# A change to a kernel

A Trainium2 kernel in Tile for eight cores. Each change is traced through the code before it is run; then its result is given, and at the end why.

## The inputs

From the reference program:

~~~python
kernel_name = 'mk_prb_d2_jaxref_r8_69645a'
~~~

The reference program's inputs, by name, type and shape, before any split over the cores:

~~~text
L0_attn_x: bfloat16 [4, 256, 512]
L0_attn_Wq: bfloat16 [512, 512]
L0_attn_Wk: bfloat16 [128, 512]
L0_attn_Wv: bfloat16 [128, 512]
L0_attn_Wo: bfloat16 [512, 512]
L0_ffn_W1: bfloat16 [512, 2048]
L0_ffn_fc1_bias: bfloat16 [2048]
L0_ffn_W2: bfloat16 [2048, 512]
L0_ffn_fc2_bias: bfloat16 [512]
L1_attn_w_qkv: bfloat16 [768, 512]
L1_attn_b_qkv: bfloat16 [768]
L1_attn_w_dense: bfloat16 [512, 512]
L1_attn_b_dense: bfloat16 [512]
L1_ffn_w12: bfloat16 [1024, 512]
L1_ffn_b12: bfloat16 [1024]
L1_ffn_w3: bfloat16 [512, 512]
L1_ffn_b3: bfloat16 [512]
~~~

## The kernel

This version passes the check below.

~~~python
import numpy as np
import ml_dtypes
import concourse.bass as bass
from concourse import mybir
from concourse.libnrt import PhysicalAddress, get_dma_mask_from_physical, logical_to_physical_core_id
BF = mybir.dt.bfloat16
F32 = mybir.dt.float32
I32 = mybir.dt.int32
ACTF = mybir.ActivationFunctionType
ALU = mybir.AluOpType
AX = mybir.AxisListType
GROUPS = [list(range(8))]
NEG = -1e30
Q2_MAX, K2_MAX = 1024.0, 81.0
Q1_MAX, K1_SUM_MAX = 16.0, 324.0
def input_shard_spec():
    all8 = ("core_a", "core_b", "hbm")
    return {
        "L0_attn_x": (("core_a", "core_b"), None, None),
        "L0_attn_Wo": (all8, None),
        "L0_ffn_W1": (None, "hbm"),
        "L0_ffn_fc1_bias": ("hbm",),
        "L0_ffn_W2": ("hbm", None),
        "L1_attn_w_qkv": (all8, None),
        "L1_attn_w_dense": (all8, None),
        "L1_ffn_w12": (all8, None),
        "L1_ffn_w3": (all8, None),
    }
def _tables():
    bf = ml_dtypes.bfloat16
    ident = np.eye(128, dtype=np.float32)
    i = np.arange(128)
    m = np.where(i[:, None] >= i[None, :], 0.0, NEG).astype(np.float32)
    consts = np.concatenate([ident, m, m.T, m.T == 0], axis=1).astype(bf)
    inv = 1.0 / (1000000.0 ** (np.arange(0, 16, 2, dtype=np.float32) / 16))
    ang = np.outer(np.arange(256, dtype=np.float32), inv.astype(np.float32))
    emb = np.concatenate([ang, ang], axis=-1)
    sin = np.sin(emb)
    sin[:, 0:8] *= -1.0
    pen = np.where(np.arange(256) < 128, NEG, 0.0)[:, None]
    rope = np.concatenate([np.cos(emb), sin, pen, pen == 0], axis=1).astype(bf)
    return consts, rope
def kernel(tc, ins, outs):
    nc = tc.nc
    consts_np, rope_np = _tables()
    consts_d = nc.inline_tensor(consts_np, name="kconsts")
    rope_d = nc.inline_tensor(rope_np, name="krope")
    with (
        tc.sbuf_pool(name="sb", bufs=1) as sb,
        tc.sbuf_pool(name="wk", bufs=2) as wk,
        tc.psum_pool(name="big", bufs=2) as pbig,
        tc.psum_pool(name="sml", bufs=4) as psml,
        tc.manual_schedule(),
    ):
        _kernel(tc, nc, ins, outs, consts_d, rope_d, sb, wk, pbig, psml)
def _kernel(tc, nc, ins, outs, consts_d, rope_d, sb, wk, pbig, psml):
    V, A, G, PE = nc.vector, nc.scalar, nc.gpsimd, nc.tensor
    def PB(dt=F32, n=512):
        return pbig.tile([128, 2, n], dt, name="pb", tag="pb")
    def PS(dt=F32, n=512):
        return psml.tile([128, n], dt, name="ps", tag="ps")
    def PM(dt=BF, n=512):
        return PS(dt, n)
    def mm(out, lhsT, rhs, start, stop):
        return PE.matmul(out, lhsT=lhsT, rhs=rhs, start=start, stop=stop, skip_group_check=True)
    def T(name, shape, dt=BF):
        return sb.tile(shape, dt, name=name)
    A.preload_act_table_set("natural_log_exp_and_others")
    x_nat = T("x_nat", [128, 2, 512])
    consts = T("consts", [128, 128])
    wkv = T("wkv", [128, 2, 512])
    wq = T("wq", [128, 4, 512])
    x_d = ins["L0_attn_x"][:].rearrange("b t d -> (b t) d")
    nc.sync.dma_start(out=x_nat[:, 0, :], in_=x_d[0:128, :])
    nc.scalar.dma_start(out=x_nat[:, 1, :], in_=x_d[128:256, :])
    nc.sync.dma_start(out=consts[:], in_=consts_d[:, 0:128])
    nc.scalar.dma_start(out=wkv[:, 0, :], in_=ins["L0_attn_Wk"][:, :])
    nc.sync.dma_start(out=wkv[:, 1, :], in_=ins["L0_attn_Wv"][:, :])
    wo = T("wo", [64, 512])
    nc.sync.dma_start(out=wo[:], in_=ins["L0_attn_Wo"][:, :])
    w1qkv = T("w1qkv", [96, 512])
    nc.sync.dma_start(out=w1qkv[:], in_=ins["L1_attn_w_qkv"][:, :])
    nc.scalar.dma_start(out=wq[:], in_=ins["L0_attn_Wq"][:, :].rearrange("(c p) d -> p c d", p=128))
    zero = T("zero", [128, 512])
    V.memset(zero[:], 0.0)
    eps = T("eps", [128, 1], F32)
    V.memset(eps[:], 1e-5)
    ones = T("ones", [128, 128])
    V.memset(ones[:], 1.0)
    W1 = T("W1", [128, 4, 1024])
    def load_w1(c):
        nc.sync.dma_start(
            out=W1[:, :, c * 512:(c + 1) * 512],
            in_=ins["L0_ffn_W1"][:, c * 512:(c + 1) * 512].rearrange("(k p) f -> p k f", p=128))
    brow = T("brow", [8, 2, 128])
    nc.sync.dma_start(out=brow[:, 0, :], in_=ins["L0_ffn_fc1_bias"][:].rearrange("(t p) -> t p", p=128))
    load_w1(0)
    load_w1(1)
    w12 = T("w12", [128, 512])
    nc.sync.dma_start(out=w12[:], in_=ins["L1_ffn_w12"][:, :])
    w3 = T("w3", [64, 512])
    nc.sync.dma_start(out=w3[:], in_=ins["L1_ffn_w3"][:, :])
    wd = T("wd", [64, 512])
    nc.sync.dma_start(out=wd[:], in_=ins["L1_attn_w_dense"][:, :])
    W2 = T("W2", [128, 8, 512])
    nc.sync.dma_start(out=W2[:], in_=ins["L0_ffn_W2"][:, :].rearrange("(k p) f -> p k f", p=128))
    nc.sync.dma_start(out=brow[:, 1, :], in_=ins["L1_ffn_b12"][:].rearrange("(t p) -> t p", p=128))
    brs = T("brs", [128, 768])
    tris = T("tris", [128, 384])
    nc.sync.dma_start(out=tris[:], in_=consts_d[:, 128:512])
    pid = nc.partition_id()
    r = pid % 2
    peer = (pid // 2) * 2 + (1 - r)
    rope = T("rope", [128, 34])
    nc.sync.dma_start(out=rope[:], in_=rope_d[bass.ds(r * 128, 128), :])
    ident = consts[:, 0:128]
    tri = tris[:, 0:128]
    triT = tris[:, 128:256]
    keep = tris[:, 256:384]
    def warm(n):
        pw = PM(F32, 256)
        for _ in range(2 * n):
            mm(pw[:], zero[:, 0:128], zero[:, 0:256], True, True)
    warm(8)
    qn = [T(f"qn{l}", [128, 2, 544]) for l in range(2)]
    kn = [T(f"kn{l}", [128, 2, 2, 4, 32]) for l in range(2)]
    vas = [T(f"va{l}", [128, 2, 8, 48]) for l in range(2)]
    oms = [T(f"om{l}", [128, 2, 48]) for l in range(2)]
    def permute(dst, src):
        G.tensor_copy(dst[:].rearrange("p (s a g e) -> p s a g e", s=2, a=2, g=4),
                      src[:].rearrange("p (s g a e) -> p s a g e", s=2, a=2, g=4))
    wop = T("wop", [64, 512])
    wdp = T("wdp", [64, 512])
    send1 = T("send1", [128, 640])
    every1 = T("every1", [128, 8, 640])
    send2 = [T(f"send2{h}", [128, 512]) for h in range(2)]
    every2 = [T(f"every2{h}", [128, 8, 512]) for h in range(2)]
    for l in range(2):
        G.memset(kn[l][:], 0.0)
        G.memset(qn[l][:], 0.0)
        G.memset(vas[l][:], 0.0)
        G.memset(oms[l][:], 0.0)
        G.memset(oms[l][:, :, 16:32], 1.0)
        if l == 0:
            permute(wop, wo)
    w3h = T("w3h", [64, 512])
    G.tensor_scalar(w3h[:], w3[:], 0.5, None, ALU.mult)
    G.tensor_copy(wdp[:].rearrange("p (a i g e) -> p a i g e", a=4, i=2, g=2),
                  wd[:].rearrange("p (a g i e) -> p a i g e", a=4, i=2, g=2))
    bb = T("bb", [128, 3, 512])
    for j, nm in enumerate(["L0_ffn_fc2_bias", "L1_attn_b_dense", "L1_ffn_b3"]):
        nc.sync.dma_start(out=bb[:, j, :], in_=ins[nm][:].unsqueeze(0).to_broadcast([128, 512]))
    nc.sync.dma_start(out=brs[:], in_=ins["L1_attn_b_qkv"][:].unsqueeze(0).to_broadcast([128, 768]))
    def qslot(l, s):
        return qn[l][:, s, 0:512].rearrange("p (i g d) -> p i g d", i=4, g=4)
    def rsqrt_cols(var, out, std=None):
        lv = wk.tile([128, out.shape[1]], F32, name="lv")
        A.activation(lv[:], var, ACTF.Ln, bias=eps[:])
        A.activation(out, lv[:], ACTF.Exp, scale=-0.5)
        if std is not None:
            A.activation(std, lv[:], ACTF.Exp, scale=0.5)
    def allgather(dst, src):
        with tc.collective(replica_groups=GROUPS, shared_outs=[dst], sems=1) as cc:
            (recv,) = cc.sems
            inc = cc.remote_dma_broadcast_einops(dst, src, remote_sem=recv, repeat="R p f -> S p R f")
            cc.wait_inc(recv, inc, acquire=[dst])
    st = T("ln_st", [128, 2, 6], F32)
    mv = T("ln_mv", [128, 2, 2], F32)
    for t in range(2):
        V.bn_stats(st[:, t, :], x_nat[:, t, :])
    for t in range(2):
        V.bn_aggr(mv[:, t, :], st[:, t, :])
    rs = T("rs", [128, 2], F32)
    rsqrt_cols(mv[:, :, 1], rs[:])
    A.preload_act_table_set("gelu_apprx_tanh_and_others")
    xn = T("xn0", [128, 2, 512])
    for t in range(2):
        V.tensor_scalar(xn[:, t, :], x_nat[:, t, :], mv[:, t, 0:1], rs[:, t:t + 1], ALU.subtract, ALU.mult)
    wkvT = T("wkvT", [128, 4, 256])
    wqT = T("wqT", [128, 4, 512])
    wkv_ps = [PM(), PM()]
    for j in range(2):
        for k in range(4):
            PE.transpose(wkv_ps[j][:, k * 128:(k + 1) * 128], wkv[:, j, k * 128:(k + 1) * 128], ident)
    V.tensor_copy(wkvT[:, :, 0:128], wkv_ps[0][:].rearrange("p (k o) -> p k o", k=4))
    A.copy(wkvT[:, :, 128:256], wkv_ps[1][:].rearrange("p (k o) -> p k o", k=4))
    def prep1():
        pt = PS(BF, 640)
        for k in range(4):
            PE.transpose(pt[:, k * 160 + 64:k * 160 + 160], w1qkv[:, k * 128:(k + 1) * 128], ident[0:96, 0:96])
        for k in range(4):
            PE.transpose(pt[:, k * 160:k * 160 + 64], wop[:, k * 128:(k + 1) * 128], ident[0:64, 0:64])
        V.tensor_copy(send1[:], pt[:])
    def prep2():
        pt = [PM(), PM()]
        for k in range(4):
            PE.transpose(pt[0][:, k * 128:(k + 1) * 128], w12[:, k * 128:(k + 1) * 128], ident)
        A.copy(send2[0][:], pt[0][:])
        for k in range(4):
            PE.transpose(pt[1][:, k * 64:(k + 1) * 64], w3h[:, k * 128:(k + 1) * 128], ident[0:64, 0:64])
        for k in range(4):
            PE.transpose(pt[1][:, 256 + k * 64:256 + (k + 1) * 64], wdp[:, k * 128:(k + 1) * 128], ident[0:64, 0:64])
        A.copy(send2[1][:], pt[1][:])
    xnT = T("xnT", [128, 4, 2, 128])
    for t in range(2):
        pt = PM()
        for k in range(4):
            PE.transpose(pt[:, k * 128:(k + 1) * 128], xn[:, t, k * 128:(k + 1) * 128], ident)
        slot = r if t == 0 else 1 - r
        V.tensor_copy(xnT[:, :, bass.ds(slot, 1), :].rearrange("p k a t -> p k (a t)"),
                      pt[:].rearrange("p (k t) -> p k t", k=4))
    va0, va1 = vas
    nr = T("nr", [128, 48], F32)
    def norms(ps, j, sc):
        sq = T(f"sq{j}", [128, 16, 16], F32)
        A.activation(sq[:].rearrange("p h d -> p (h d)"), ps[:], ACTF.Square, scale=sc)
        sqs.append((sq, j))
    sqs = []
    def reduce_norms():
        sq, j = sqs.pop(0)
        V.tensor_reduce(nr[:, j * 16:(j + 1) * 16], sq[:], AX.X, ALU.add)
    def kproj0():
        pk = PM(F32, 256)
        for t in range(2):
            for k in range(4):
                mm(pk[:, t * 128:(t + 1) * 128], xnT[:, k, t, :], wkvT[:, k, 0:128], k == 0, k == 3)
        V.tensor_copy(kn[0][:, :, :, :, 0:16].rearrange("p t s g d -> p t (s g) d"),
                      pk[:].rearrange("p (t g d) -> p t g d", t=2, g=8))
        norms(pk, 2, (Q2_MAX / K2_MAX) ** 0.5)
    def vproj0():
        pv = PM(F32, 256)
        for t in range(2):
            for k in range(4):
                mm(pv[:, t * 128:(t + 1) * 128], xnT[:, k, t, :], wkvT[:, k, 128:256], k == 0, k == 3)
        V.tensor_copy(va0[:, :, :, 16:32], pv[:].rearrange("p (t g d) -> p t g d", t=2, g=8))
    def qproj0(s):
        pq = PM(F32, 256)
        for k in range(4):
            mm(pq[:], xnT[:, k, 0, :], wqT[:, k, s * 256:(s + 1) * 256], k == 0, k == 3)
        V.tensor_copy(qslot(0, s)[:, :, :, 0:16].rearrange("p i g d -> p g i d"),
                      pq[:].rearrange("p (g i d) -> p g i d", g=4, i=4))
        norms(pq, s, 1.0)
    qTt = [T(f"qT{l}", [128, 2, 4, 128]) for l in range(2)]
    def q_T(l, s, eng):
        pt = PM(BF)
        for i in range(4):
            PE.transpose(pt[:, i * 128:(i + 1) * 128], qn[l][:, s, i * 128:(i + 1) * 128], ident)
        eng(qTt[l][:, s], pt[:].rearrange("p (i t) -> p i t", i=4))
    def k_T(l, slots, dst, eng):
        pt = PM(BF, len(slots) * 256)
        for a, t in enumerate(slots):
            for s in range(2):
                c = (a * 2 + s) * 128
                PE.transpose(pt[:, c:c + 128], kn[l][:, t, s].rearrange("p g d -> p (g d)"), ident)
        eng(dst, pt[:].rearrange("p (a s t) -> p a s t", a=len(slots), s=2))
    kTs = [T(f"kT{l}", [128, 2, 2, 128]) for l in range(2)]
    kT0, kT1 = kTs
    bcf = T("bcf", [128, 8], F32)
    hT = T("hT", [128, 8, 256])
    def ffn_up(*tiles):
        for a in tiles:
            ps = PM(F32, 256)[:]
            for k in range(4):
                mm(ps, W1[:, k, a * 128:(a + 1) * 128], xnT[:, k, :, :].rearrange("p t c -> p (t c)"), k == 0, k == 3)
            A.activation(hT[:, a, :], ps, ACTF.Gelu_apprx_tanh, bias=bcf[:, a:a + 1])
    fsend = T("fsend", [128, 2])
    every_f = T("every_f", [128, 8, 2])
    safe = T("safe", [128, 1], F32)
    def check0():
        big = wk.tile([128, 1], F32, name="big")
        V.tensor_reduce(big[:], nr[:], AX.X, ALU.max)
        V.tensor_scalar(fsend[:, 0:1], big[:], Q2_MAX, None, ALU.is_gt)
    def all_safe(out, bad):
        ps = PM(F32, 8)
        mm(ps[:, 0:1], ones[:], bad, True, True)
        V.tensor_scalar(out, ps[:, 0:1], 0.5, None, ALU.is_lt)
    badk = T("badk", [128, 1])
    def check1():
        big = wk.tile([128, 1], F32, name="big1")
        V.tensor_reduce(big[:], qn[1][:].rearrange("p s (h d) -> p (s h) d", d=32)[:, :, 0:16], AX.XY, ALU.max,
                        apply_absolute_value=True)
        V.scalar_tensor_tensor(fsend[:, 1:2], big[:], Q1_MAX, badk[:], ALU.is_gt, ALU.add)
        allgather(every_f[:], fsend[:])
    def any_bad():
        ps = PM(F32, 16)
        mm(ps[0:1, 0:16], ones[:, 0:1], every_f[:].rearrange("p r c -> p (r c)"), True, True)
        tot = T("tot", [1, 1], F32)
        V.tensor_reduce(tot[:], ps[0:1, 0:16], AX.X, ALU.max)
        fl = T("fl", [1, 1], I32)
        V.tensor_scalar(fl[:], tot[:], 0.5, None, ALU.is_gt)
        return nc.values_load(fl[0:1, 0:1], min_val=0, max_val=1)
    rzs = [T(f"rz{n}", [128, 128], F32) for n in range(3)]
    os = [T(f"os{n}", [128, 128], F32) for n in range(3)]
    def AV(l, n, last=False, out=None, late=False):
        s = n // 2
        if out:
            zz, oo = out
        elif last:
            zz, oo = PM(F32, 128)[:], PM(F32, 128)[:]
        else:
            p = PM(F32, 256)
            zz, oo = p[:, 0:128], p[:, 128:256]
        for what, out in ((1, zz), (0, oo)):
            for kt in range(2):
                for par in range(2):
                    cols = slice(16 - 16 * par, 48 - 16 * par)
                    for c in range(4):
                        if l == 0:
                            g = c
                            P = PT0[s][:, n % 2, g, kt, par * 128:(par + 1) * 128]
                        else:
                            g, i = n % 2 * 2 + c % 2, c // 2 * 2 + par
                            P = PT1[:, kt, s, g, i * 128:(i + 1) * 128]
                        w = vas[l][:, kt, s * 4 + g, cols] if what == 0 else oms[l][:, kt, cols]
                        mm(out[c * 32:c * 32 + 32, :], w, P, kt + par == 0, kt + par == 2)
        if late:
            V.reciprocal(rzs[n][:], zz)
            def norm():
                A.copy(os[n][:], oo)
                G.tensor_tensor(ctxT[l][:, n, :], os[n][:], rzs[n][:], ALU.mult)
            return norm
        rz = wk.tile([128, 128], F32, name="rz")
        V.reciprocal(rz[:], zz)
        V.tensor_tensor(ctxT[l][:, n, :], oo, rz[:], ALU.mult)
    def outproj(ps, l, every, ks):
        for k in ks:
            mm(ps[:], ctxT[l][:, k, :], every(k), False, k == 3)
    ctxT = [T(f"ctxT{l}", [128, 4, 128]) for l in range(2)]
    PT0 = [T(f"PT0_{s}", [128, 2, 4, 2, 256]) for s in range(2)]
    PT1 = T("PT1", [128, 2, 2, 4, 512])
    qTs = [[qTt[l][:, s] for s in range(2)] for l in range(2)]
    scale = [0.25, 1.0 / 16]
    def probs0(n, gp):
        s, ip = n // 2, n % 2
        pb = PB()
        for kt in range(2):
            for gg in range(2):
                rows = slice(32 * (gp * 2 + gg), 32 * (gp * 2 + gg) + 32)
                mm(pb[:, gg, kt * 256:(kt + 1) * 256], kT0[rows, kt, s, :],
                   qTs[0][s][rows, ip * 2:ip * 2 + 2, :].rearrange("p i q -> p (i q)"), True, True)
        A.activation(PT0[s][:, ip, gp * 2:gp * 2 + 2, :, :].rearrange("p g k q -> p g (k q)"), pb[:], ACTF.Exp,
                     scale=scale[0])
    def own_mask():
        pb = PB()
        for b in range(2):
            mm(pb[:, b, :].rearrange("p (a k) -> p a k", a=4), ident,
               triT.unsqueeze(1).to_broadcast([128, 4, 128]), True, False)
        return pb
    def probs1(slot, s, gp, pb=None):
        masked = pb is not None
        pb = pb or PB()
        for ip in range(2):
            for gg in range(2):
                rows = slice(32 * (gp * 2 + gg), 32 * (gp * 2 + gg) + 32)
                mm(pb[:, gg, ip * 256:(ip + 1) * 256], kT1[rows, slot, s, :],
                   qTs[1][s][rows, ip * 2:ip * 2 + 2, :].rearrange("p i q -> p (i q)"), not masked, True)
        P = PT1[:, slot, s, gp * 2:gp * 2 + 2, :]
        A.activation(P, pb[:], ACTF.Exp, scale=scale[1])
        if slot == 0 and not masked:
            P = P.rearrange("p g (i q) -> p (g i) q", i=4)
            G.tensor_tensor(P, P, keep.unsqueeze(1).to_broadcast([128, 8, 128]), ALU.mult)
    def true_max(l):
        for s in range(2):
            for g in range(4):
                rows = slice(32 * g, 32 * g + 32)
                pb = PB()
                for i in range(4):
                    for kt in range(2):
                        out = pb[:, i // 2, (i % 2) * 256 + kt * 128:(i % 2) * 256 + (kt + 1) * 128]
                        if l == 1:
                            mm(out, ident, tri if kt == 0 else rope[:, 32:33].to_broadcast([128, 128]), True, False)
                        mm(out, qTs[l][s][rows, i, :], kTs[l][rows, kt, s, :], l == 0, True)
                nm = wk.tile([128, 4], F32, name="nm")
                V.tensor_reduce(nm[:], pb[:].rearrange("p a (b k) -> p (a b) k", b=2), AX.X, ALU.max, negate=True)
                nms = wk.tile([128, 4], F32, name="nms")
                V.tensor_scalar(nms[:], nm[:], scale[l], None, ALU.mult)
                P = wk.tile([128, 4, 256], BF, name="P")
                for i in range(4):
                    A.activation(P[:, i, :], pb[:, i // 2, (i % 2) * 256:(i % 2) * 256 + 256], ACTF.Exp,
                                 bias=nms[:, i:i + 1], scale=scale[l])
                pt = PB(BF)
                for i in range(4):
                    for kt in range(2):
                        PE.transpose(pt[:, kt, i * 128:(i + 1) * 128], P[:, i, kt * 128:(kt + 1) * 128], ident)
                for kt in range(2):
                    if l == 1:
                        V.tensor_copy(PT1[:, kt, s, g, :], pt[:, kt, :])
                    else:
                        V.tensor_copy(PT0[s][:, :, g, kt, :], pt[:, kt, :].rearrange("p (a c) -> p a c", a=2))
            for ip in range(2):
                AV(l, s * 2 + ip)
    ya = [T(f"ya{c}", [128, 8, 256]) for c in range(2)]
    ysend = T("ysend", [128, 512])
    every_y = T("every_y", [128, 8, 512])
    def ffn_down(ps, col, a0, a1, stop=True):
        for a in range(a0, a1):
            mm(ps[:], hT[:, a, col:col + 128], W2[:, a, :], a == 0, a == 7 and stop)
    for kk in range(2):
        pt = PB(BF)
        for k2 in range(2):
            for c in range(4):
                k = kk * 2 + k2
                PE.transpose(pt[:, k2, c * 128:(c + 1) * 128], wq[:, c, k * 128:(k + 1) * 128], ident)
        (A.copy if kk == 0 else V.tensor_copy)(wqT[:, kk * 2:kk * 2 + 2, :], pt[:])
    ps = PM(BF, 8)
    PE.transpose(ps[:, 0:8], brow[0:8, 0, :], ident[0:8, 0:8])
    V.tensor_copy(bcf[:], ps[:, 0:8])
    kproj0()
    qproj0(0)
    qproj0(1)
    ffn_up(0)
    reduce_norms()
    reduce_norms()
    reduce_norms()
    check0()
    ffn_up(1, 2, 3, 4)
    all_safe(safe[:], fsend[:, 0:1])
    times_safe = lambda out, in_: V.tensor_scalar(out, in_, safe[:], None, ALU.mult)
    ffn_up(5, 6)
    k_T(0, (0, 1), kT0[:], V.tensor_copy)
    ffn_up(7)
    q_T(0, 0, times_safe)
    prep1()
    allgather(every1[:], send1[:])
    xb = T("xb", [128, 512], F32)
    G.tensor_tensor(xb[:], x_nat[:, bass.ds(r, 1), :].rearrange("p a f -> p (a f)"), bb[:, 0, :], ALU.add)
    b1 = T("b1", [128, 512], F32)
    G.tensor_tensor(b1[:], bb[:, 1, :], bb[:, 2, :], ALU.add)
    for c in range(2):
        G.memset(ya[c][:], 0.0)
    A.preload_act_table_set("natural_log_exp_and_others")
    probs0(0, 0)
    probs0(0, 1)
    q_T(0, 1, times_safe)
    py = PS()
    ffn_down(py, 128, 0, 5)
    probs0(1, 0)
    ffn_down(py, 128, 5, 8)
    V.tensor_copy(ysend[:], py[:])
    allgather(every_y[:], ysend[:])
    probs0(1, 1)
    vproj0()
    AV(0, 0)
    probs0(2, 0)
    py2 = PS()
    ffn_down(py2, 0, 0, 1)
    probs0(2, 1)
    AV(0, 1)
    ffn_down(py2, 0, 1, 2)
    probs0(3, 0)
    probs0(3, 1)
    ffn_down(py2, 0, 2, 5)
    xb2 = T("xb2", [128, 512], F32)
    G.tensor_tensor(xb2[:], xb[:], every_y[:, bass.ds(peer, 1), :].rearrange("p a f -> p (a f)"), ALU.add)
    norm = AV(0, 2, late=True)
    ffn_down(py2, 0, 5, 6)
    norm()
    woT = lambda k: every1[:, :, k * 160:k * 160 + 64]
    AV(0, 3, last=True)
    ffn_down(py2, 0, 6, 8, False)
    py = py2
    outproj(py, 0, woT, (0, 1, 2, 3))
    x1 = T("x1", [128, 512], F32)
    st1 = T("ln_st1", [128, 6], F32)
    mv1 = T("ln_mv1", [128, 2], F32)
    rs1 = T("rs1", [128, 1], F32)
    xn1 = T("xn1", [128, 512])
    xn1T = T("xn1T", [128, 4, 128])
    xs1T = T("xs1T", [128, 4, 128])
    std1 = T("std1", [128, 1], F32)
    diag = T("diag", [128, 128])
    rdiag = T("rdiag", [128, 128], F32)
    rsb = T("rsb", [128, 128], F32)
    ones32 = T("ones32", [128, 128], F32)
    G.memset(ones32[:], 1.0)
    qkv = T("qkv", [128, 2, 4, 6, 16])
    kvs = T("kvs", [128, 260])
    every_kv = T("every_kv", [128, 8, 260])
    safek = T("safek", [128, 2], F32)
    msk = T("msk", [128, 1], F32)
    G.tensor_copy(msk[:], rope[:, 33:34])
    V.tensor_scalar(oms[1][:, 1, 16:32], oms[1][:, 1, 16:32], msk[:], None, ALU.mult)
    b12 = T("b12", [128, 8])
    ps = PM(BF, 8)
    PE.transpose(ps[:, 0:8], brow[0:8, 1, :], ident[0:8, 0:8])
    V.tensor_copy(b12[:], ps[:, 0:8])
    met = T("met", [128, 2])
    G.memset(met[:], 0.0)
    u = T("u", [128, 512], F32)
    x4T = T("x4T", [128, 4, 128])
    x1p = T("x1p", [128, 512], F32)
    y = T("y", [128, 512])
    e12 = every2[0][:].rearrange("p s (k o) -> p s k o", k=4)
    wdT = lambda k: every2[1][:, :, 256 + k * 64:256 + (k + 1) * 64]
    out_v = outs[0][:].rearrange("b (h p) d -> p (b h) d", p=128)
    G.memset(kvs[:, 256:260], 0.0)
    clamp = lambda out, in_: V.tensor_scalar(out, in_, Q1_MAX, -Q1_MAX, ALU.min, ALU.max)
    def qkv_mm(out, s0, s1, c0, c1):
        bias = brs[:, s0 * 96:s1 * 96].rearrange("p (g o) -> p g o", o=96)[:, :, c0:c1]
        for k in range(4):
            mm(out, xn1T[:, k, :], every1[:, s0:s1, k * 160 + 64 + c0:k * 160 + 64 + c1], k == 0, False)
        mm(out, diag[:], bias, False, True)
    def rope_to(dst, src, shape, name):
        a, b = shape
        cos = rope[:, 0:16].unsqueeze(1).unsqueeze(1).to_broadcast([128, a, b, 16])
        t1 = wk.tile([128, a, b, 16], BF, name=name + "1")
        t2 = wk.tile([128, a, b, 16], BF, name=name + "2")
        V.tensor_tensor(t1[:], src, cos, ALU.mult)
        for hlf in range(2):
            sin = rope[:, 16 + hlf * 8:24 + hlf * 8].unsqueeze(1).unsqueeze(1).to_broadcast([128, a, b, 8])
            V.tensor_tensor(t2[:, :, :, hlf * 8:hlf * 8 + 8], src[:, :, :, 8 - hlf * 8:16 - hlf * 8], sin, ALU.mult)
        V.tensor_tensor(dst, t1[:], t2[:], ALU.add)
    def rope_q(s):
        rope_to(qslot(1, s)[:, :, :, 0:16].rearrange("p i g d -> p g i d"), qkv[:, s, :, 0:4, :], (4, 4), "rq")
    def ffn1_up(half, pg, a0, a1):
        if a0 == 0:
            mm(pg[:].rearrange("p (a t) -> p a t", a=4), ident,
               b12[:, half * 4:half * 4 + 4].unsqueeze(2).to_broadcast([128, 4, 128]), True, False)
        for a in range(a0, a1):
            for k in range(4):
                mm(pg[:, a * 128:(a + 1) * 128], e12[:, half * 4 + a, k, :], xs1T[:, k, :], False, k == 3)
    def to_first(cc, arm):
        me = arm.logical % 8
        phys = [logical_to_physical_core_id(arm.logical - me + q, arm.node_id_4) for q in range(8)]
        mask = [get_dma_mask_from_physical(p, phys[0]) for p in phys]
        if me == 0:
            cc.wait_entry_barrier(synchronizes=[ya[0][:], ya[1][:]])
        to = PhysicalAddress.from_phys(phys[0], node_id=arm.node_id_4)
        for c in range(2):
            for h in range(2):
                sem, rows = cc.sems[c * 2 + h], slice(h * 64, h * 64 + 64)
                if me == 0:
                    cc.wait_inc(sem, sum(m.bit_count() for m in mask[1:]), acquire=[ya[c][rows]])
                else:
                    cc.remote_dma(ya[c][rows, me, :], y[rows, c * 256:(c + 1) * 256], remote_sem=sem, pid=to.pnc,
                                  routing_id=to.rid, dma_engine_mask=mask[me])
    def layer1(py, fast):
        V.tensor_tensor(x1[:], py[:], xb2[:], ALU.add)
        G.tensor_tensor(x1p[:], x1[:], b1[:], ALU.add)
        if fast:
            prep2()
            allgather(every2[0][:], send2[0][:])
            masked = [own_mask(), own_mask()]
        V.bn_stats(st1[:], x1[:])
        V.bn_aggr(mv1[:], st1[:])
        rsqrt_cols(mv1[:, 1:2], rs1[:], std1[:])
        V.tensor_scalar(xn1[:], x1[:], mv1[:, 0:1], None, ALU.subtract)
        G.tensor_scalar(diag[:], ident, std1[:], None, ALU.mult)
        G.tensor_scalar(rdiag[:], ident, rs1[:], None, ALU.mult)
        if fast:
            A.preload_act_table_set("exp_and_others")
        pt = PM()
        for k in range(4):
            PE.transpose(pt[:, k * 128:(k + 1) * 128], xn1[:, k * 128:(k + 1) * 128], ident)
        V.tensor_copy(xn1T[:], pt[:].rearrange("p (k t) -> p k t", k=4))
        def q_mm(s):
            pq = PM(F32, 256)[:]
            qkv_mm(pq, 4 * s, 4 * s + 4, 0, 64)
            A.activation(qkv[:, s, :, 0:4, :].rearrange("p g a d -> p g (a d)"), pq.rearrange("p (g f) -> p g f", g=4),
                         ACTF.Copy, scale=rs1[:])
        pk = PM(F32, 128)[:]
        qkv_mm(pk, 0, 8, 64, 80)
        A.activation(qkv[:, :, :, 4, :], pk.rearrange("p (s g d) -> p s g d", s=2, g=4), ACTF.Copy, scale=rs1[:])
        ks = wk.tile([128, 1], F32, name="ks")
        junk = wk.tile([128, 128], BF, name="junk")
        A.activation(junk[:], pk, ACTF.Square, scale=rs1[:], accum_out=ks[:])
        q_mm(0)
        pr = PM(F32, 128)
        mm(pr[:], ones32[:], rdiag[:], True, True)
        A.copy(rsb[:], pr[:])
        G.tensor_tensor(xs1T[:], xn1T[:], rsb[:].unsqueeze(1).to_broadcast([128, 4, 128]), ALU.mult)
        pv = PM(F32, 128)
        qkv_mm(pv[:], 0, 8, 80, 96)
        A.activation(kvs[:, 128:256], pv[:], ACTF.Copy, scale=rs1[:])
        kown = kn[1][:, 0, :, :, 0:16]
        rope_to(kown, qkv[:, :, :, 4, :], (2, 4), "rk")
        A.copy(kvs[:, 0:128].rearrange("p (s g d) -> p s g d", s=2, g=4), kown)
        V.tensor_scalar(badk[:], ks[:], K1_SUM_MAX, None, ALU.is_gt)
        rope_q(0)
        all_safe(safek[:, 0:1], badk[:])
        G.tensor_copy(kvs[:, 256:257], safek[:, 0:1])
        allgather(every_kv[:], kvs[:])
        if fast:
            allgather(every2[1][:], send2[1][:])
        q_mm(1)
        G.tensor_copy(va1[:, 0, :, 16:32], kvs[:, 128:256].rearrange("p (g d) -> p g d", g=8))
        cp = clamp if fast else V.tensor_copy
        def cpk(slot):
            if not fast:
                return V.tensor_copy
            if slot == 0:
                return lambda out, in_: A.activation(out, in_, ACTF.Copy, scale=safek[:, 0:1])
            return lambda out, in_: V.tensor_scalar(out, in_, safek[:, slot:slot + 1], None, ALU.mult)
        k_T(1, (0,), kT1[:, 0:1], cpk(0))
        q_T(1, 0, cp)
        if fast:
            for n in range(2):
                probs1(0, 0, n, masked[n])
        rope_q(1)
        pg = [PS(), PS()]
        ffn1_up(0, pg[0], 0, 1)
        q_T(1, 1, cp)
        ffn1_up(0, pg[0], 1, 2)
        V.tensor_copy(safek[:, 1:2], every_kv[:, bass.ds(peer, 1), 256:257].rearrange("p c f -> p (c f)"))
        V.tensor_copy(kn[1][:, 1, :, :, 0:16],
                      every_kv[:, bass.ds(peer, 1), 0:128].rearrange("p c (s g d) -> p (c s) g d", s=2, g=4))
        G.tensor_scalar(va1[:, 1, :, 16:32],
                        every_kv[:, bass.ds(peer, 1), 128:256].rearrange("p c (g d) -> p (c g) d", g=8), msk[:], 1.0,
                        ALU.mult, ALU.mult)
        if fast:
            probs1(0, 1, 0)
        ffn1_up(0, pg[0], 2, 4)
        if fast:
            probs1(0, 1, 1)
        k_T(1, (1,), kT1[:, 1:2], cpk(1))
        ffn1_up(1, pg[1], 0, 2)
        A.activation(u[:], pg[0][:], ACTF.Tanh, scale=0.5)
        pz = PS()
        def gate():
            V.tensor_tensor(x4T[:].rearrange("p a t -> p (a t)"), u[:], pg[1][:], ALU.mult)
        def ffn1_down(a0, a1):
            for k in range(a0, a1):
                mm(pz[:], x4T[:, k, :], every2[1][:, :, k * 64:(k + 1) * 64], k == 0, False)
        if fast:
            check1()
        V.scalar_tensor_tensor(u[:], u[:], 1.0, pg[0][:], ALU.add, ALU.mult)
        if fast:
            probs1(1, 0, 0)
            ffn1_up(1, pg[1], 2, 4)
            probs1(1, 0, 1)
            gate()
            norms1 = [AV(1, 0, late=True)]
            probs1(1, 1, 0)
            norms1.append(AV(1, 1, late=True))
            probs1(1, 1, 1)
            ffn1_down(0, 1)
            pb = PB()
            norms1.append(AV(1, 2, out=(pb[:, 0, 0:128], pb[:, 1, 0:128]), late=True))
            ffn1_down(1, 2)
            for norm in norms1:
                norm()
            AV(1, 3, last=True, out=(PB()[:, 0, 0:128], PM(F32, 128)[:]))
            ffn1_down(2, 4)
            outproj(pz, 1, wdT, (0, 1, 2))
            outproj(pz, 1, wdT, (3,))
        else:
            ffn1_up(1, pg[1], 2, 4)
            gate()
            ffn1_down(0, 4)
            true_max(1)
            outproj(pz, 1, wdT, range(4))
        with tc.collective(replica_groups=GROUPS, shared_outs=[ya[0][:], ya[1][:]], sems=5) as cc:
            for c in range(2):
                cs = slice(c * 256, (c + 1) * 256)
                V.tensor_tensor(y[:, cs], pz[:, cs], x1p[:, cs], ALU.add)
            if fast:
                for arm in tc.SwitchCoreId([mybir.EngineType.Pool]):
                    to_first(cc, arm)
                passed = cc.remote_sem_update_broadcast(cc.sems[4], release=[met[:]]).ins
                cc.wait_inc(cc.sems[4], passed.remote_sem_inc(), acquire=[met[:]])
            else:
                for c in range(2):
                    inc = cc.remote_dma_broadcast_einops(ya[c][:], y[:, c * 256:(c + 1) * 256], remote_sem=cc.sems[c],
                                                         repeat="R p f -> S p R f")
                    cc.wait_inc(cc.sems[c], inc, acquire=[ya[c][:]])
        nc.sync.dma_start(out=out_v[:, 0, :], in_=y[:])
        for c in range(2):
            for h in range(2):
                rows = slice(h * 64, h * 64 + 64)
                (nc.sync if h == 0 else nc.scalar).dma_start(out=out_v[rows, 1:8, c * 256:(c + 1) * 256],
                                                             in_=ya[c][rows, 1:8, :])
        return any_bad() if fast else None
    flag = layer1(py, True)
    with tc.If(flag != 0):
        for s in range(2):
            q_T(0, s, V.tensor_copy)
        true_max(0)
        py = PS()
        ffn_down(py, 0, 0, 8, False)
        outproj(py, 0, woT, range(4))
        layer1(py, False)
~~~

## The check

Each version is built for the chip and then run in the instruction-level simulator with its race detector on. The run must end, and the outputs must be finite and agree with the reference within bounds. A version can fail by a data race, a semaphore race, a deadlock, NaN or inf, wrong values, a read of memory that it has not written, or a refusal by the build. The simulator fills memory that was never written with NaN and refuses most reads of bytes that still belong to an earlier tile. Tile gives a tile its slot at its first write; tiles of one tag take their slots in the order in which the code first writes them, while other ready work may be reordered; a deadlock over slots is found when the kernel is built. The race detector takes semaphore waits and drains, with what follows from them, as order. Queue order serves between TensorE's matmuls and transposes, except in the row-tile case below; on another engine it does not order a compute instruction's write after an earlier compute instruction's read, whatever the distance. It also counts as data races, when nothing orders them, two engines on one PSUM bank and 32-partition quadrant, reads included; two matmuls from different row tiles of one tiling mode into one bank and quadrant; and two Pool instructions in which different Q7 cores both read or both write the same 16 partitions, the cores being counted from each operand's start partition. A wait on an engine's compute instruction covers its earlier compute instructions. Most reads of SBUF or PSUM bytes last written under another tensor's name are refused, padding included.

## Change 1, to the kernel above

~~~diff
--- before.py
+++ after.py
@@ -124,13 +124,7 @@
     warm(8)
     qn = [T(f"qn{l}", [128, 2, 544]) for l in range(2)]
     kn = [T(f"kn{l}", [128, 2, 2, 4, 32]) for l in range(2)]
-    vas = [T(f"va{l}", [128, 2, 8, 48]) for l in range(2)]
-    oms = [T(f"om{l}", [128, 2, 48]) for l in range(2)]
-    def permute(dst, src):
-        G.tensor_copy(dst[:].rearrange("p (s a g e) -> p s a g e", s=2, a=2, g=4),
-                      src[:].rearrange("p (s g a e) -> p s a g e", s=2, a=2, g=4))
-    wop = T("wop", [64, 512])
-    wdp = T("wdp", [64, 512])
+    vas = [T(f"va{l}", [128, 2, 8, 17]) for l in range(2)]
     send1 = T("send1", [128, 640])
     every1 = T("every1", [128, 8, 640])
     send2 = [T(f"send2{h}", [128, 512]) for h in range(2)]
@@ -138,24 +132,21 @@
     for l in range(2):
         G.memset(kn[l][:], 0.0)
         G.memset(qn[l][:], 0.0)
-        G.memset(vas[l][:], 0.0)
-        G.memset(oms[l][:], 0.0)
-        G.memset(oms[l][:, :, 16:32], 1.0)
-        if l == 0:
-            permute(wop, wo)
+        G.memset(vas[l][:], 1.0)
     w3h = T("w3h", [64, 512])
     G.tensor_scalar(w3h[:], w3[:], 0.5, None, ALU.mult)
-    G.tensor_copy(wdp[:].rearrange("p (a i g e) -> p a i g e", a=4, i=2, g=2),
-                  wd[:].rearrange("p (a g i e) -> p a i g e", a=4, i=2, g=2))
+    ya = [T(f"ya{c}", [128, 8, 256]) for c in range(2)]
+    for c in range(2):
+        G.memset(ya[c][:], 0.0)
     bb = T("bb", [128, 3, 512])
     for j, nm in enumerate(["L0_ffn_fc2_bias", "L1_attn_b_dense", "L1_ffn_b3"]):
         nc.sync.dma_start(out=bb[:, j, :], in_=ins[nm][:].unsqueeze(0).to_broadcast([128, 512]))
     nc.sync.dma_start(out=brs[:], in_=ins["L1_attn_b_qkv"][:].unsqueeze(0).to_broadcast([128, 768]))
     def qslot(l, s):
         return qn[l][:, s, 0:512].rearrange("p (i g d) -> p i g d", i=4, g=4)
-    def rsqrt_cols(var, out, std=None):
+    def rsqrt_cols(var, out, std=None, eps=eps[:], scale=1.0):
         lv = wk.tile([128, out.shape[1]], F32, name="lv")
-        A.activation(lv[:], var, ACTF.Ln, bias=eps[:])
+        A.activation(lv[:], var, ACTF.Ln, bias=eps, scale=scale)
         A.activation(out, lv[:], ACTF.Exp, scale=-0.5)
         if std is not None:
             A.activation(std, lv[:], ACTF.Exp, scale=0.5)
@@ -189,7 +180,7 @@
         for k in range(4):
             PE.transpose(pt[:, k * 160 + 64:k * 160 + 160], w1qkv[:, k * 128:(k + 1) * 128], ident[0:96, 0:96])
         for k in range(4):
-            PE.transpose(pt[:, k * 160:k * 160 + 64], wop[:, k * 128:(k + 1) * 128], ident[0:64, 0:64])
+            PE.transpose(pt[:, k * 160:k * 160 + 64], wo[:, k * 128:(k + 1) * 128], ident[0:64, 0:64])
         V.tensor_copy(send1[:], pt[:])
     def prep2():
         pt = [PM(), PM()]
@@ -199,7 +190,7 @@
         for k in range(4):
             PE.transpose(pt[1][:, k * 64:(k + 1) * 64], w3h[:, k * 128:(k + 1) * 128], ident[0:64, 0:64])
         for k in range(4):
-            PE.transpose(pt[1][:, 256 + k * 64:256 + (k + 1) * 64], wdp[:, k * 128:(k + 1) * 128], ident[0:64, 0:64])
+            PE.transpose(pt[1][:, 256 + k * 64:256 + (k + 1) * 64], wd[:, k * 128:(k + 1) * 128], ident[0:64, 0:64])
         A.copy(send2[1][:], pt[1][:])
     xnT = T("xnT", [128, 4, 2, 128])
     for t in range(2):
@@ -232,7 +223,7 @@
         for t in range(2):
             for k in range(4):
                 mm(pv[:, t * 128:(t + 1) * 128], xnT[:, k, t, :], wkvT[:, k, 128:256], k == 0, k == 3)
-        V.tensor_copy(va0[:, :, :, 16:32], pv[:].rearrange("p (t g d) -> p t g d", t=2, g=8))
+        V.tensor_copy(va0[:, :, :, 0:16], pv[:].rearrange("p (t g d) -> p t g d", t=2, g=8))
     def qproj0(s):
         pq = PM(F32, 256)
         for k in range(4):
@@ -289,39 +280,29 @@
         fl = T("fl", [1, 1], I32)
         V.tensor_scalar(fl[:], tot[:], 0.5, None, ALU.is_gt)
         return nc.values_load(fl[0:1, 0:1], min_val=0, max_val=1)
-    rzs = [T(f"rz{n}", [128, 128], F32) for n in range(3)]
-    os = [T(f"os{n}", [128, 128], F32) for n in range(3)]
-    def AV(l, n, last=False, out=None, late=False):
-        s = n // 2
-        if out:
-            zz, oo = out
-        elif last:
-            zz, oo = PM(F32, 128)[:], PM(F32, 128)[:]
-        else:
-            p = PM(F32, 256)
-            zz, oo = p[:, 0:128], p[:, 128:256]
-        for what, out in ((1, zz), (0, oo)):
-            for kt in range(2):
+    ctx = [T(f"ctx{l}", [128, 4, 128]) for l in range(2)]
+    def AV_tile():
+        return PS()[:, 0:272].rearrange("p (n h e) -> p n h e", n=2, h=8)
+    def AV(l, O, n, pairs=(0, 1), kts=(0, 1)):
+        for ip in pairs:
+            for gg in range(2):
                 for par in range(2):
-                    cols = slice(16 - 16 * par, 48 - 16 * par)
-                    for c in range(4):
+                    g, i = n % 2 * 2 + gg, ip * 2 + par
+                    for kt in kts:
                         if l == 0:
-                            g = c
-                            P = PT0[s][:, n % 2, g, kt, par * 128:(par + 1) * 128]
+                            P = PT0[n // 2][:, ip, g, kt, par * 128:(par + 1) * 128]
                         else:
-                            g, i = n % 2 * 2 + c % 2, c // 2 * 2 + par
-                            P = PT1[:, kt, s, g, i * 128:(i + 1) * 128]
-                        w = vas[l][:, kt, s * 4 + g, cols] if what == 0 else oms[l][:, kt, cols]
-                        mm(out[c * 32:c * 32 + 32, :], w, P, kt + par == 0, kt + par == 2)
-        if late:
-            V.reciprocal(rzs[n][:], zz)
-            def norm():
-                A.copy(os[n][:], oo)
-                G.tensor_tensor(ctxT[l][:, n, :], os[n][:], rzs[n][:], ALU.mult)
-            return norm
-        rz = wk.tile([128, 128], F32, name="rz")
-        V.reciprocal(rz[:], zz)
-        V.tensor_tensor(ctxT[l][:, n, :], oo, rz[:], ALU.mult)
+                            P = PT1[:, kt, n // 2, g, i * 128:(i + 1) * 128]
+                        mm(O[:, n % 2, gg * 4 + i, :], P, vas[l][:, kt, n // 2 * 4 + g, :], kt == 0, kt == 1)
+    def norm(l, O, n):
+        rz = wk.tile([128, 8], F32, name="rz")
+        V.reciprocal(rz[:].unsqueeze(2), O[:, n % 2, :, 16:17])
+        V.tensor_tensor(ctx[l][:, n, :].rearrange("p (h d) -> p h d", d=16), O[:, n % 2, :, 0:16],
+                        rz[:].unsqueeze(2).to_broadcast([128, 8, 16]), ALU.mult)
+    def ctx_T(l, n):
+        pt = PM(BF, 128)
+        PE.transpose(pt[:], ctx[l][:, n, :], ident)
+        V.tensor_copy(ctxT[l][:, n, :], pt[:])
     def outproj(ps, l, every, ks):
         for k in ks:
             mm(ps[:], ctxT[l][:, k, :], every(k), False, k == 3)
@@ -330,8 +311,8 @@
     PT1 = T("PT1", [128, 2, 2, 4, 512])
     qTs = [[qTt[l][:, s] for s in range(2)] for l in range(2)]
     scale = [0.25, 1.0 / 16]
-    def probs0(n, gp):
-        s, ip = n // 2, n % 2
+    def probs0(n, ip):
+        s, gp = n // 2, n % 2
         pb = PB()
         for kt in range(2):
             for gg in range(2):
@@ -387,9 +368,11 @@
                         V.tensor_copy(PT1[:, kt, s, g, :], pt[:, kt, :])
                     else:
                         V.tensor_copy(PT0[s][:, :, g, kt, :], pt[:, kt, :].rearrange("p (a c) -> p a c", a=2))
-            for ip in range(2):
-                AV(l, s * 2 + ip)
-    ya = [T(f"ya{c}", [128, 8, 256]) for c in range(2)]
+            O = AV_tile()
+            for n in (2 * s, 2 * s + 1):
+                AV(l, O, n)
+                norm(l, O, n)
+                ctx_T(l, n)
     ysend = T("ysend", [128, 512])
     every_y = T("every_y", [128, 8, 512])
     def ffn_down(ps, col, a0, a1, stop=True):
@@ -426,43 +409,55 @@
     G.tensor_tensor(xb[:], x_nat[:, bass.ds(r, 1), :].rearrange("p a f -> p (a f)"), bb[:, 0, :], ALU.add)
     b1 = T("b1", [128, 512], F32)
     G.tensor_tensor(b1[:], bb[:, 1, :], bb[:, 2, :], ALU.add)
-    for c in range(2):
-        G.memset(ya[c][:], 0.0)
     A.preload_act_table_set("natural_log_exp_and_others")
+    woT = lambda k: every1[:, :, k * 160:k * 160 + 64]
     probs0(0, 0)
     probs0(0, 1)
     q_T(0, 1, times_safe)
     py = PS()
-    ffn_down(py, 128, 0, 5)
+    ffn_down(py, 128, 0, 4)
     probs0(1, 0)
-    ffn_down(py, 128, 5, 8)
+    ffn_down(py, 128, 4, 6)
+    probs0(1, 1)
+    ffn_down(py, 128, 6, 8)
     V.tensor_copy(ysend[:], py[:])
     allgather(every_y[:], ysend[:])
-    probs0(1, 1)
+    probs0(2, 0)
     vproj0()
-    AV(0, 0)
-    probs0(2, 0)
+    probs0(2, 1)
+    Os = [AV_tile()]
+    AV(0, Os[0], 0)
+    norm(0, Os[0], 0)
+    AV(0, Os[0], 1)
+    norm(0, Os[0], 1)
+    probs0(3, 0)
+    ctx_T(0, 0)
     py2 = PS()
     ffn_down(py2, 0, 0, 1)
-    probs0(2, 1)
-    AV(0, 1)
-    ffn_down(py2, 0, 1, 2)
-    probs0(3, 0)
     probs0(3, 1)
-    ffn_down(py2, 0, 2, 5)
+    ctx_T(0, 1)
+    Os.append(AV_tile())
+    AV(0, Os[1], 2)
+    norm(0, Os[1], 2)
+    ffn_down(py2, 0, 1, 4)
+    AV(0, Os[1], 3, pairs=(0,))
+    ctx_T(0, 2)
+    ffn_down(py2, 0, 4, 6)
+    AV(0, Os[1], 3, pairs=(1,))
+    norm(0, Os[1], 3)
     xb2 = T("xb2", [128, 512], F32)
-    G.tensor_tensor(xb2[:], xb[:], every_y[:, bass.ds(peer, 1), :].rearrange("p a f -> p (a f)"), ALU.add)
-    norm = AV(0, 2, late=True)
-    ffn_down(py2, 0, 5, 6)
-    norm()
-    woT = lambda k: every1[:, :, k * 160:k * 160 + 64]
-    AV(0, 3, last=True)
     ffn_down(py2, 0, 6, 8, False)
     py = py2
-    outproj(py, 0, woT, (0, 1, 2, 3))
+    outproj(py, 0, woT, (0, 1, 2))
+    ctx_T(0, 3)
+    V.tensor_tensor(xb2[:], xb[:], every_y[:, bass.ds(peer, 1), :].rearrange("p a f -> p (a f)"), ALU.add)
+    outproj(py, 0, woT, (3,))
     x1 = T("x1", [128, 512], F32)
-    st1 = T("ln_st1", [128, 6], F32)
-    mv1 = T("ln_mv1", [128, 2], F32)
+    sum1 = T("sum1", [128, 1], F32)
+    ss1 = T("ss1", [128, 1], F32)
+    sq1 = T("sq1", [128, 512])
+    eps2 = T("eps2", [128, 1], F32)
+    G.memset(eps2[:], 1e-5 * 512 ** 2)
     rs1 = T("rs1", [128, 1], F32)
     xn1 = T("xn1", [128, 512])
     xn1T = T("xn1T", [128, 4, 128])
@@ -479,7 +474,7 @@
     safek = T("safek", [128, 2], F32)
     msk = T("msk", [128, 1], F32)
     G.tensor_copy(msk[:], rope[:, 33:34])
-    V.tensor_scalar(oms[1][:, 1, 16:32], oms[1][:, 1, 16:32], msk[:], None, ALU.mult)
+    G.tensor_scalar(va1[:, 1, :, 16:17], va1[:, 1, :, 16:17], msk[:], 1.0, ALU.mult, ALU.mult)
     b12 = T("b12", [128, 8])
     ps = PM(BF, 8)
     PE.transpose(ps[:, 0:8], brow[0:8, 1, :], ident[0:8, 0:8])
@@ -535,16 +530,15 @@
                     cc.remote_dma(ya[c][rows, me, :], y[rows, c * 256:(c + 1) * 256], remote_sem=sem, pid=to.pnc,
                                   routing_id=to.rid, dma_engine_mask=mask[me])
     def layer1(py, fast):
-        V.tensor_tensor(x1[:], py[:], xb2[:], ALU.add)
+        V.scalar_tensor_tensor(x1[:], py[:], 1.0, xb2[:], ALU.mult, ALU.add, accum_out=sum1[:])
+        V.tensor_scalar(xn1[:], x1[:], 512.0, sum1[:], ALU.mult, ALU.subtract)
+        A.activation(sq1[:], x1[:], ACTF.Square, scale=-512.0, bias=sum1[:], accum_out=ss1[:])
+        rsqrt_cols(ss1[:], rs1[:], std1[:], eps2[:], 1.0 / 512)
         G.tensor_tensor(x1p[:], x1[:], b1[:], ALU.add)
         if fast:
             prep2()
             allgather(every2[0][:], send2[0][:])
             masked = [own_mask(), own_mask()]
-        V.bn_stats(st1[:], x1[:])
-        V.bn_aggr(mv1[:], st1[:])
-        rsqrt_cols(mv1[:, 1:2], rs1[:], std1[:])
-        V.tensor_scalar(xn1[:], x1[:], mv1[:, 0:1], None, ALU.subtract)
         G.tensor_scalar(diag[:], ident, std1[:], None, ALU.mult)
         G.tensor_scalar(rdiag[:], ident, rs1[:], None, ALU.mult)
         if fast:
@@ -583,7 +577,7 @@
         if fast:
             allgather(every2[1][:], send2[1][:])
         q_mm(1)
-        G.tensor_copy(va1[:, 0, :, 16:32], kvs[:, 128:256].rearrange("p (g d) -> p g d", g=8))
+        G.tensor_copy(va1[:, 0, :, 0:16], kvs[:, 128:256].rearrange("p (g d) -> p g d", g=8))
         cp = clamp if fast else V.tensor_copy
         def cpk(slot):
             if not fast:
@@ -604,7 +598,7 @@
         V.tensor_copy(safek[:, 1:2], every_kv[:, bass.ds(peer, 1), 256:257].rearrange("p c f -> p (c f)"))
         V.tensor_copy(kn[1][:, 1, :, :, 0:16],
                       every_kv[:, bass.ds(peer, 1), 0:128].rearrange("p c (s g d) -> p (c s) g d", s=2, g=4))
-        G.tensor_scalar(va1[:, 1, :, 16:32],
+        G.tensor_scalar(va1[:, 1, :, 0:16],
                         every_kv[:, bass.ds(peer, 1), 128:256].rearrange("p c (g d) -> p (c g) d", g=8), msk[:], 1.0,
                         ALU.mult, ALU.mult)
         if fast:
@@ -627,21 +621,30 @@
         if fast:
             probs1(1, 0, 0)
             ffn1_up(1, pg[1], 2, 4)
+            Os = [AV_tile()]
+            AV(1, Os[0], 0)
             probs1(1, 0, 1)
             gate()
-            norms1 = [AV(1, 0, late=True)]
+            norm(1, Os[0], 0)
+            AV(1, Os[0], 1, kts=(0,))
             probs1(1, 1, 0)
-            norms1.append(AV(1, 1, late=True))
+            AV(1, Os[0], 1, kts=(1,))
+            norm(1, Os[0], 1)
+            ctx_T(1, 0)
+            ffn1_down(0, 1)
             probs1(1, 1, 1)
-            ffn1_down(0, 1)
-            pb = PB()
-            norms1.append(AV(1, 2, out=(pb[:, 0, 0:128], pb[:, 1, 0:128]), late=True))
-            ffn1_down(1, 2)
-            for norm in norms1:
-                norm()
-            AV(1, 3, last=True, out=(PB()[:, 0, 0:128], PM(F32, 128)[:]))
-            ffn1_down(2, 4)
-            outproj(pz, 1, wdT, (0, 1, 2))
+            Os.append(AV_tile())
+            AV(1, Os[1], 2)
+            norm(1, Os[1], 2)
+            AV(1, Os[1], 3, kts=(0,))
+            ctx_T(1, 1)
+            ffn1_down(1, 4)
+            outproj(pz, 1, wdT, (0, 1))
+            AV(1, Os[1], 3, kts=(1,))
+            ctx_T(1, 2)
+            norm(1, Os[1], 3)
+            outproj(pz, 1, wdT, (2,))
+            ctx_T(1, 3)
             outproj(pz, 1, wdT, (3,))
         else:
             ffn1_up(1, pg[1], 2, 4)
~~~

### Trace

1. The hunks in order.
- Setup: `oms`, `permute`, `wop` and `wdp` go. `vas` shrinks to [128, 2, 8, 17] and is filled with 1.0. The `ya` memsets move earlier.
- `rsqrt_cols` gains `eps` and `scale`.
- `prep1`/`prep2` transpose `wo` and `wd` directly.
- `vproj0` writes columns 0:16.
- `AV` becomes `AV_tile`, `AV`, `norm` and `ctx_T`: output has queries on partitions, 16 value columns and one sum column per head, in a `ps`-tag bank.
- `probs0` takes (n, ip), and `true_max` uses the new helpers.
- Layer 0 is reordered, with `xb2` on VectorE.
- LayerNorm 1 uses `sum1`, `ss1`, `eps2`.
- `va1` column 16 of slot 1 is multiplied by `msk`, and `va1` writes move to 0:16.
- Layer 1 attention is reordered, with two `kts` splits.

2. Does the unpermuted weight match the new context order? For tile n, s = n//2, g = n%2*2+gg and the head slot is gg*4+i. The column is n*128 + gg*64 + i*16 + d, which equals s*256 + g*64 + i*16 + d. `qproj0` splits its columns as `"p (g i d)"` with s*256 in front, the same order. Blocks k*128 of `wo` therefore meet `ctxT[l][:, k, :]` naturally. Layer 1's `qkv[:, s, :, 0:4, :]` is likewise (s, g, i, d). This closes.

3. Are the probabilities present before each layer 0 `AV`? `probs0(n, ip)` writes `PT0[s][:, ip, gp*2:gp*2+2]`, with gp = n%2. `AV(0, Os[0], 0)` reads s=0, g 0..1, both ip, after (0,0) and (0,1). n=1 follows both (1,x), n=2 follows both (2,x), and n=3 follows both (3,x). Each is written first.

4. Shapes: `PS()[:, 0:272]` is 2*8*17 = 272 fp32, or 1088 of 2048 bytes, so one bank. lhsT `P` is [128 keys, 128 queries], rhs is [128 keys, 17], out is [128, 17]: legal. `norm` reads one PSUM input and one SBUF input per instruction, within the PSUM page's limit of one PSUM tensor for VectorE. Column 16 of `va` stays 1.0 because all later value writes stop at 16, except the `msk` scaling of slot 1.

5. LayerNorm: `xn1` = 512x − sum = 512(x − mean). `ss1` sums (sum − 512x)² = 512²·512·var. With scale 1/512 and bias 1e-5·512², `Ln` sees 512²(var + 1e-5). So `rs1` = 1/(512·std) and `std1` = 512·std. The scaled bias through `diag` and the final `scale=rs1[:]` cancel. `eps2` is filled by a memset before `layer1`. The arithmetic holds.

6. Can the four `ps` slots deadlock? Around layer 1's attention, `pg[0]` ends with the second `u` write, before `AV_tile`'s first write. `pg[1]`, `Os[0]`, later `pz` and one `ctx_T` tile are at most four. `pg[1]` ends at `gate()`, before `pz` begins. `Os[0]` ends at `norm(1, Os[0], 1)`, before `Os[1]` is first written. In layer 0 the live set is `py2`, one `O` and a transpose tile, plus at most `py` or `pv` draining. No circular wait appears.

7. Does splitting an accumulation over kt survive in one bank? The flags are `mm(O[:, n % 2, gg * 4 + i, :], P, vas..., kt == 0, kt == 1)`. With the default `kts=(0, 1)` each head starts and at once accumulates: head 0 starts, adds; head 1 starts (clearing the bank's bits, not data), adds. Head 0 is already finished, so its data stands. Layer 0's `pairs` split keeps both kt together and is equally sound.

8. Now `AV(1, Os[0], 1, kts=(0,))`. Eight matmuls all run with start True, into one bank and all four quadrants:
- first trip ip=0, gg=0, par=0: slot 0, columns 136..152, bits set;
- second, par=1: slot 1, columns 153..169, start clears slot 0's bits;
- a middle trip, ip=1, gg=0, par=0: slot 2, clearing every earlier bit;
- last, ip=1, gg=1, par=1: slot 7, columns 255..271; only these bits remain set.

The Trainium skill, on its PSUM page, says a start matmul clears written bits over the whole 2 KiB bank on the quadrants it touches, and that a later matmul without it overwrites where the bit is clear.

9. Then `probs1(1, 1, 0)` works in `pb` banks, and `AV(1, Os[0], 1, kts=(1,))` runs eight matmuls with start False. Slots 0 to 6 find clear bits and overwrite; slot 7 adds. Seven heads lose the own-key half entirely, sum column included. The same occurs in `AV(1, Os[1], 3, kts=(0,))` and its kts=(1,) partner. Every schedule that keeps TensorE order does this, and no line restores the bits.

10. What values result? kt=1 is the peer slot, with values scaled by `msk`. `msk` is `rope[:, 33:34]`, that is `pen == 0`, and `pen` is NEG for positions below 128. For r = 0 the rows are 0..127, so `msk` = 0. Both `va1[:, 1, :, 0:16]` and `va1[:, 1, :, 16:17]` are then exact zeros. Finite probabilities times zero give O = 0 and sum = 0 for those seven heads.

11. `norm` runs `V.reciprocal` on 0, giving inf, then multiplies 0 by inf, giving NaN in `ctx[1]`. `ctx_T` transposes it through a matmul with the identity, `outproj` spreads it over whole rows of `pz`, and `y` carries it out. On r = 1 cores the sum is nonzero, so those values are finite but wrong.

12. Remaining order: VectorE's `norm(1, Os[0], 0)` reads the bank that `AV(1, Os[0], 1, ...)` writes; Tile orders same-bank pairs within a tensor. The in-place Pool scaling of `va1` uses partitions from 0 on both sides, each core its own. No earlier failure is seen.

13. Weighing: the bit loss is certain, and on the four even cores it becomes 0/0 before any comparison with the reference. Merely wrong values on odd cores rank after. The forecast is NaN or inf; the doubt is whether the simulator clears bits bank-wide.

Verdict before the run: it produces NaN or inf (chance of passing: 7 in 100).

### Result

The version produced NaN or inf.

~~~text
concourse.bass_interp.WorkerFailure: Worker process crashed during simulation: 1 (exit code 1), 3 (exit code 1), 5 (exit code 1), 7 (exit code 1)
Worker 1 raised bass_rust.NonfiniteError: rz_878 has 14336 nonfinite elements, 87.5%
(The other workers' errors are in this exception's `raised`, and on stderr.)
~~~

## Trying a fix

Steps 8 to 11 found this. `rz` read through its broadcast counts 128*8*16 = 16384; 14336 is seven of eight heads. Workers 1, 3, 5, 7 are likely step 10's r = 0 cores, numbered otherwise. Each head needs both kt adjacent; the `pairs` split supplies that for n=1 and n=3.

~~~diff
--- before.py
+++ after.py
@@ -627,7 +627,7 @@
             gate()
             norm(1, Os[0], 0)
-            AV(1, Os[0], 1, kts=(0,))
+            AV(1, Os[0], 1, pairs=(0,))
             probs1(1, 1, 0)
-            AV(1, Os[0], 1, kts=(1,))
+            AV(1, Os[0], 1, pairs=(1,))
             norm(1, Os[0], 1)
             ctx_T(1, 0)
@@ -637,9 +637,9 @@
             AV(1, Os[1], 2)
             norm(1, Os[1], 2)
-            AV(1, Os[1], 3, kts=(0,))
+            AV(1, Os[1], 3, pairs=(0,))
             ctx_T(1, 1)
             ffn1_down(1, 4)
             outproj(pz, 1, wdT, (0, 1))
-            AV(1, Os[1], 3, kts=(1,))
+            AV(1, Os[1], 3, pairs=(1,))
             ctx_T(1, 2)
             norm(1, Os[1], 3)
~~~

Every head now starts and finishes in consecutive matmuls, so a later start clears only bits of finished sums. `probs1(1, 0, 1)` precedes both n=1 calls and `probs1(1, 1, 1)` both n=3 calls, so all probabilities exist. Matmul counts, tiles and their first-write order stay as they were. The crash came before the end of the run, so an ordering fault or a wrong value in the final part could still appear. Chance of passing: 87 in 100.

The patched version passed the check.

The run confirms that splitting by `pairs` removes the nonfinite values and that no later fault hid behind them; the patched version was not run on a chip. The patch cures the fault, but "Each head needs both kt adjacent" is false: no other head's start may fall between them. Keeping the `kts` split with a start flag only on the first matmul of its `kts=(0,)` pass, and none in the `kts=(1,)` pass, would also do by the same rule: that start clears the bank's bits, and each other head's first matmul then overwrites. Given up are first passes that read own-slot probabilities alone; `kts` is left unused.

## Why change 1 failed

The rule is the one on the Trainium skill's PSUM page: a start clears the written bits over the whole bank on the quadrants written, and a later matmul without it overwrites where a bit is clear. Before the change each start in `AV` wrote 32 partitions, its own quadrant, so the starts of the four `c` cleared nothing of each other. On a chip the partial sums would be lost too, since the page measured this overwriting on trn2 with no error raised (not run).

The trace in hindsight. The forecast was right. Steps 8 and 9 decided it, and steps 10 and 11 carried the lost half to a zero sum and inf. Step 4 is loose, since the `V.reciprocal` in `norm` reads only PSUM and no SBUF input. The result settles the doubt of step 13: nonfinite values in seven of eight heads show that the simulator clears bits over the bank. The message stops at `rz`, so the NaN in `ctx[1]` that step 11 foresees was not reached. The "four even cores" of step 13 follow from `r = pid % 2`; the message lists odd workers, and their numbering is not printed. The wrong finite values on r = 1 cores are not reported, since the run stopped before any comparison; the patched version removes their cause as well.

To carry over. When a change splits accumulation of several column groups in one PSUM bank into separate passes, check which matmuls carry the start flag: while any group in that bank and quadrant is still open, no other group may issue a start, because each such start makes the open groups lose their partial sums.
